# A change to a kernel

A Trainium2 kernel in Tile. Each change is traced through the code before it is run; then its result is given, and at the end why.

## The inputs

From the reference program:

~~~python
kernel_name = 'mk_seq_postln_d1_jaxref_r8_73ab13'
~~~

The reference program's inputs, by name, type and shape:

~~~text
L0_attn_x: float32 [2, 1024, 256]
L0_attn_qkv: float32 [256, 768]
L0_attn_o_proj: float32 [256, 256]
L0_attn_gamma: float32 [256]
L0_attn_beta: float32 [256]
L0_ffn_wq: float32 [256, 2048]
L0_ffn_bq: float32 [2048]
L0_ffn_wk: float32 [256, 2048]
L0_ffn_bk: float32 [2048]
L0_ffn_wv: float32 [256, 2048]
L0_ffn_bv: float32 [2048]
L0_ffn_wo: float32 [2048, 256]
L0_ffn_bo: float32 [256]
L0_ffn_ln1_w: float32 [256]
L0_ffn_ln1_b: float32 [256]
L0_ffn_ln2_w: float32 [256]
L0_ffn_ln2_b: float32 [256]
L0_ffn_w_gate: float32 [256, 4]
L0_ffn_we1: float32 [4, 256, 256]
L0_ffn_be1: float32 [4, 256]
L0_ffn_we2: float32 [4, 256, 256]
L0_ffn_be2: float32 [4, 256]
~~~

## The kernel

This version passes the check below. Parts that the changes do not touch are left out, as marked.

~~~python
import math
from collections import deque
from functools import partial
from contextlib import ExitStack
import concourse.bass as bass
import concourse.tile as tile
from concourse import mybir
from concourse.bass import ds, ts
from concourse.masks import make_identity
from concourse._compat import with_exitstack
F32 = mybir.dt.float32
AF = mybir.ActivationFunctionType
# ... lines 13 to 15 left out
P = 128
# ... lines 17 to 22 left out
def kernel_body(
# ... lines 24 to 30 left out
    wq: bass.AP,
    bq: bass.AP,
    wk: bass.AP,
# ... lines 34 to 49 left out
):
    nc = tc.nc
    B, S, D = x.shape
    DC = D // P
    NT = S // P
    NTT = B * NT
    NB = S // 512
    H = wq.shape[1] // HD
    GH = 2
    G = H // GH
    GW = GH * HD
    E, I = be1.shape
    IC = I // P
    SCALE_A = 1.0 / math.sqrt(D)
    SCALE_B = 1.0 / math.sqrt(HD)
    ctx.enter_context(tc.manual_schedule())
    const = ctx.enter_context(tc.tile_pool(name="const", bufs=1))
    wpool = ctx.enter_context(tc.tile_pool(name="wpool", bufs=1))
    work = ctx.enter_context(tc.tile_pool(name="work", bufs=2))
    small = ctx.enter_context(tc.tile_pool(name="small", bufs=4))
    bpool = ctx.enter_context(tc.tile_pool(name="bpool", bufs=2))
    ps_sc = ctx.enter_context(tc.tile_pool(name="ps_sc", bufs=2, space=PSUM))
    ps_tr = ctx.enter_context(tc.tile_pool(name="ps_tr", bufs=2, space=PSUM))
    dpool = ctx.enter_context(tc.tile_pool(name="dpool", bufs=1, space=bass.MemoryType.DRAM))
    ps_acc = ctx.enter_context(tc.tile_pool(name="ps_acc", bufs=1, space=PSUM))
    side = [0]
    def xn_tile():
        side[0] ^= 1
        return pair_sb[:, ts(side[0], 4 * D)].rearrange("p (k d) -> p k d", d=D)
# ... lines 79 to 88 left out
        ),
    )
    sections = []
    for part in vectors:
        rows, n0 = [], n_par
        for name, v in part:
            cols[name] = n_par
            rows.append((n_par - n0, v.rearrange("(c p) -> c p", p=P)))
            n_par += v.shape[0] // P
        sections.append((n0, n_par - n0, rows))
    ident = const.tile([P, P], F32, name="ident")
# ... lines 100 to 105 stand in the diff
    apool = a_ctx.enter_context(tc.tile_pool(name="apool", bufs=1))
    par_r = [
        apool.tile([n, P], F32, tag=f"par_r{k}", name="par_r")
        for k, (_, n, _) in enumerate(sections)
    ]
    lent = [const.tile([P, 3 * 512], F32, name=f"lent{b}") for b in range(B)]
    qkv_sb = lent[0].rearrange("p (c n) -> p c n", c=DC)
    op_sb, wqk, wvo = (
        lent[1][:, ts(k, DC * D)].rearrange("p (c n) -> p c n", c=DC) for k in range(3)
    )
    qkv_r = qkv.rearrange("(c p) n -> p c n", p=P)
    for k in range(0, 4, 2):
        nc.sync.dma_start(x1[:, k : k + 2, :], xr[:, k : k + 2, :])
    for w in range(3):
        nc.scalar.dma_start(qkv_sb[:, :, ts(w, D)], qkv_r[:, :, ts(w, D)])
    nc.scalar.dma_start(op_sb, o_proj.rearrange("(c p) n -> p c n", p=P))
    for k in range(4, NTT, 4):
        nc.sync.dma_start(x1[:, k : k + 4, :], xr[:, k : k + 4, :])
    eps_t = const.tile([P, 1], F32, name="eps_t")
    nc.vector.memset(eps_t[:, 0:1], EPS)
    nc.scalar.preload_act_table_set(TABLE)
    for at, v in sections[0][2]:
        nc.gpsimd.dma_start(par_r[0][at : at + v.shape[0], :], v)
    limit = const.tile([P, P], F32, name="limit")
# ... lines 130 to 136 left out
        pattern=[[-1, P]],
        channel_multiplier=1,
    )
    rank = const.tile([P, NT, E], F32, name="rank")
    for e in range(E):
        nc.gpsimd.memset(rank[:, :, e : e + 1], float(E - e))
    for at, v in sections[1][2]:
        nc.gpsimd.dma_start(par_r[1][at : at + v.shape[0], :], v)
    bo_sb = const.tile([P, D], F32, name="bo_sb")
    nc.gpsimd.dma_start(bo_sb, bo.partition_broadcast(P))
    rope_sb = const.tile([P, 2, S], F32, name="rope_sb")
# ... lines 148 to 150 left out
    par = const.tile([P, n_par], F32, name="par")
    xT = const.tile([P, DC, B * S], F32, name="xT")
    hx = const.tile([P, NTT * D], F32, name="hx")
    h = hx.rearrange("p (n d) -> p n d", d=D)
    xnT = hx.rearrange("p (b c s) -> p b c s", b=B, c=DC)
    flip = [0]
    def evacuate(dst, src):
        flip[0] ^= 1
        if flip[0]:
            nc.scalar.copy(dst, src)
        else:
            nc.vector.tensor_copy(dst, src)
    def ln_stats(mv, k, src):
        st = small.tile([P, 6], F32, tag="st", name="st")
        nc.vector.bn_stats(out=st, in_=src)
        nc.vector.bn_aggr(out=mv[:, k, :], in_=st)
    def ln_rstd(rstd, var, eps=0.0):
        nc.scalar.activation(rstd, var, AF.Ln, bias=eps)
        nc.scalar.activation(rstd, rstd, AF.Exp, scale=-0.5)
    def ln_apply(dst, src, mean, rstd, eng=nc.vector):
        eng.tensor_scalar(dst, src, mean, rstd, ALU.subtract, ALU.mult)
    def transposed(dst, xn, c, wcol, bcol):
        pt = ps_tr.tile([P, 512], F32, tag="tr", name="pt")
        for k in range(4):
            nc.tensor.transpose(pt[:, ts(k, P)], xn[:, k, ts(c, P)], ident)
        w, b = par[:, wcol + c : wcol + c + 1], par[:, bcol + c : bcol + c + 1]
        if c % 2:
# ... lines 178 to 187 stand in the diff
        nc.tensor.transpose(pt[:, :n], par_r[k], ident[:n, :n])
        nc.vector.tensor_copy(par[:, n0 : n0 + n], pt[:, :n])
        if k:
            c = cols["bq"]
            bq_par = par[:, c : c + wq.shape[1] // P]
            nc.vector.tensor_scalar(bq_par, bq_par, SCALE_B, None, ALU.mult)
    def weights_transposed(w):
        pt = ps_tr.tile([P, 512], F32, tag="tr", name="pt")
        for c in range(DC):
            for kc in range(DC):
                nc.tensor.transpose(
                    pt[:, ds(kc * D + c * P, P)],
                    qkv_sb[:, c, ds(w * D + kc * P, P)],
                    ident,
                )
        nc.scalar.copy(wT[:, w, :, :].rearrange("p c n -> p (c n)"), pt)
    def weight_product(dst, w, rhs, scale):
        pa = acc_tile()
        for m in range(DC):
            for kc in range(DC):
                nc.tensor.matmul(
                    pa[:, ts(m, D)],
                    lhsT=wT[:, w, kc, ts(m, P)],
                    rhs=rhs(kc),
                    start=(kc == 0),
                    stop=(kc == DC - 1),
                )
        nc.scalar.activation(dst.rearrange("p c n -> p (c n)"), pa, AF.Copy, scale=scale)
    mv_x = [small.tile([P, NT, 2], F32, tag=f"mvx{b}", name="mvx", bufs=1) for b in range(B)]
    rstd_x = [small.tile([P, NT], F32, tag=f"rsx{b}", name="rsx", bufs=1) for b in range(B)]
    xn0 = {}
    def a_stats(b, tiles):
        for k in tiles:
            ln_stats(mv_x[b], k, x1[:, b * NT + k, :])
        cs = slice(tiles[0], tiles[-1] + 1)
        ln_rstd(rstd_x[b][:, cs], mv_x[b][:, cs, 1], eps_t[:, 0:1])
    def a_norm(b, j):
        xn = xn_tile()
        for k in range(4):
            i = 4 * j + k
            ln_apply(
                xn[:, k, :], x1[:, b * NT + i, :], mv_x[b][:, i, 0:1], rstd_x[b][:, i : i + 1]
# ... lines 230 to 235 left out
    def a_query(b, j, m):
        pa = acc_tile()
        for c in range(DC):
            nc.tensor.matmul(
# ... lines 240 to 243 left out
                stop=(c == DC - 1),
            )
        evacuate(xT[:, m, ds(b * S + j * 512, 512)], pa)
    def a_value(b, i):
        pa = acc_tile()
        for k in range(2):
            for c in range(DC):
                nc.tensor.matmul(
                    pa[:, ts(k, D)],
# ... lines 253 to 255 left out
                    stop=(c == DC - 1),
                )
        nc.scalar.activation(
            va[b][:, i : i + 2, :].rearrange("p i d -> p (i d)"), pa, AF.Copy, scale=0.5
        )
    PR = 3
    mv_a = [small.tile([P, NT, 2], F32, tag=f"mva{b}", name="mva", bufs=1) for b in range(B)]
    def softmax_row(sc, i, later=False):
        L = (i + 1) * P
        nc.vector.tensor_tensor(sc[:, ts(i, P)], sc[:, ts(i, P)], limit, ALU.min)
        nmx = small.tile([P, 1], F32, tag="nmx", name="nmx")
        nc.vector.tensor_reduce(nmx, sc[:, :L], AX.X, ALU.max, negate=True)
        pr = work.tile([P, S], F32, tag="pr", name="pr", bufs=PR)
        sm = small.tile([P, 1], F32, tag="sm", name="sm")
        def exponential():
            nc.scalar.activation(pr[:, :L], sc[:, :L], AF.Exp, bias=nmx, accum_out=sm)
        if not later:
            exponential()
        return pr, sm, exponential
    def transposed_row(pr, i, dst):
        for c0 in range(0, i + 1, 4):
            n = min(4, i + 1 - c0)
            pt = ps_tr.tile([P, 512], F32, tag="tr", name="pt")
            for c in range(n):
                nc.tensor.transpose(pt[:, ts(c, P)], pr[:, ts(c0 + c, P)], ident)
            src = pt[:, : n * P].rearrange("p (c s) -> p c s", s=P)
            if c0:
# ... lines 283 to 290 stand in the diff
            b, i = self.b, self.i
            L = (i + 1) * P
            sc = ps_sc.tile([P, S], F32, tag="sc", name="sc")
            for n0 in range(0, L, 512):
                n = min(512, L - n0)
                for c in range(DC):
                    nc.tensor.matmul(
                        sc[:, ds(n0, n)],
                        lhsT=xT[:, c, ds(b * S + i * P, P)],
                        rhs=xnT[:, b, c, ds(n0, n)],
# ... lines 301 to 321 stand in the diff
                )
            t = x1[:, b * NT + i, :]
            nc.vector.scalar_tensor_tensor(t, pa[:, :D], self.rs, t, ALU.mult, ALU.add)
            ln_stats(mv_a[b], i, t)
            if i % 4 == 3:
                a_finish(b, i // 4)
    xn1, rr, nbs = {}, {}, {}
    def a_finish(b, j):
        var = mv_a[b][:, 4 * j : 4 * j + 4, 1]
        v = small.tile([P, 2, 4], F32, tag="vx", name="vx")
        nc.vector.tensor_scalar(v[:, 0, :], var, EPS / 4, None, ALU.add)
        nc.vector.scalar_tensor_tensor(v[:, 1, :], v[:, 0, :], EPS, var, ALU.mult, ALU.add)
        r = small.tile([P, 2, 4], F32, tag=f"rx{b}{j}", name="rx", bufs=1)
        ln_rstd(r, v)
        rr[b, j] = r
    def a_rfinish(b, j):
        r = rr[b, j]
        nb = small.tile([P, 4], F32, tag=f"nb{b}{j}", name="nb", bufs=1)
# ... lines 340 to 344 left out
    def a_apply(b, j, ks):
        r, xn = rr[b, j], xn1[b, j]
        for k in ks:
            i = 4 * j + k
            t = x1[:, b * NT + i, :]
            mean = mv_a[b][:, i, 0:1]
            ln_apply(xn[:, k, :], t, mean, r[:, 1, k : k + 1])
    def a_residual(b, i):
        t = x1[:, b * NT + i, :]
        k = i % 4
        nc.scalar.activation(
            t, t, AF.Identity, bias=nbs[b, i // 4][:, k : k + 1], scale=rr[b, i // 4][:, 0, k : k + 1]
        )
        nc.gpsimd.tensor_tensor(h[:, b * NT + i, :], t, bo_sb, ALU.add)
    def x_transposed(b, j, c):
        transposed(
            xT[:, c, ds(b * S + j * 512, 512)], xn1[b, j], c, cols["ln1_w"], cols["ln1_b"]
        )
    wg, vg, aT, qk = {}, {}, {}, {}
    def load_weights(g, names):
        eng = nc.sync if g else nc.gpsimd
        for name in names:
            if name == "wo":
                t = wpool.tile([P, GH, D], F32, tag="wo", name="wo_g")
                src = wo[ts(g, GW), :].rearrange("(c p) n -> p c n", p=P)
            else:
                t = wpool.tile([P, DC, GW], F32, tag=name, name=f"{name}_g")
                w = {"wq": wq, "wk": wk, "wv": wv}[name]
                src = w[:, ts(g, GW)].rearrange("(c p) n -> p c n", p=P)
            eng.dma_start(t, src)
            wg[name] = t
    def scale_queries():
        t = wg["wq"].rearrange("p c n -> p (c n)")
        nc.gpsimd.tensor_scalar(t, t, SCALE_B, None, ALU.mult)
# ... lines 379 to 385 stand in the diff
            eng.tensor_tensor(t[:, cs], t[:, cs], rope_sb[:, 0, cs], ALU.mult)
            nc.gpsimd.tensor_tensor(t[:, cs], t[:, cs], rot, ALU.add)
        rope_later.append(rest)
    HELP = ()
    BUFS = {"wq": 3, "wk": 4}
    def head_tile(u, name):
        if (u, name) not in qk:
            qk[u, name] = bpool.tile([P, S], F32, tag=f"T{name}", name=f"T{name}", bufs=BUFS[name])
        return qk[u, name]
    def b_project(u, name, n):
        g, b, hh = u
        bcol = cols["bq" if name == "wq" else "bk"] + g * GH + hh
        t = head_tile(u, name)
        pa = acc_tile()
        for c in range(DC):
            nc.tensor.matmul(
                pa,
                lhsT=wg[name][:, c, ts(hh, HD)],
                rhs=xT[:, c, ds(b * S + n * 512, 512)],
                start=(c == 0),
                stop=(c == DC - 1),
# ... lines 407 to 414 left out
    def x_block(b, j, k):
        return xT[:, j - 1, ds(b * S + (k - 1) * 512, 512)]
    def weight_sums(name):
        t = lpool.tile([P, 3, HD], F32, tag=f"S{name}", name="S")
        s1, s2, s4 = (t[:, k, :] for k in range(3))
        a11, a12, a21, a22 = (weight_block(name, i, j) for i in (1, 2) for j in (1, 2))
        nc.gpsimd.tensor_tensor(s1, a21, a22, ALU.add)
        nc.gpsimd.tensor_tensor(s2, s1, a11, ALU.subtract)
        nc.gpsimd.tensor_tensor(s4, a12, s2, ALU.subtract)
        nc.gpsimd.tensor_tensor(a21, a11, a21, ALU.subtract)
        sums[name] = {1: s1, 2: s2, 3: a21, 4: s4}
    def x_sums(b, n):
        t1, t2, t4 = (lent[b][:, ts(k, 512)] for k in range(3))
        b11, b12, b21, b22 = (x_block(b, j, k) for j in (1, 2) for k in (1, 2))
        out, in0, in1 = ((t1, b12, b11), (t2, b22, t1), (t4, b21, t2), (b12, b22, b12))[n]
        nc.vector.tensor_tensor(out, in0, in1, ALU.subtract)
        sums[b] = {1: t1, 2: t2, 3: b12, 4: t4}
    def seven_products(g, b, name, wide):
        st = {}
        value = name == "wv"
        heads = [(g, b, hh) for hh in range(GH)]
# ... lines 436 to 450 left out
        def bias(i):
            c = cols["bq" if name == "wq" else "bk"] + g * GH + i - 1
            return par[:, c : c + 1]
        def place(i, k):
            if value:
                return vg[g, b][:, 4 * (k - 1) : 4 * k, ts(i - 1, HD)]
            return head_tile(heads[i - 1], name)[:, ts(k - 1, 512)]
        def shaped(t):
            return t.rearrange("p (n d) -> p n d", d=HD) if value else t
        def kept(pa, i):
            t = lpool.tile([P, 512], F32, tag="part", name="part", bufs=2)
            moved(t, pa, i)
            return t
        def moved(dst, pa, i):
            if value:
                nc.scalar.copy(dst, pa)
            else:
                nc.scalar.activation(dst, pa, AF.Identity, bias=bias(i))
        def done(i, k):
            if not value:
                eng = nc.vector if (g, b) == pairs[1] and name in HELP else nc.gpsimd
                rotated(head_tile(heads[i - 1], name), ts(k - 1, 512), eng)
        def summed(i, k, pa, t):
            nc.vector.tensor_tensor(place(i, k), shaped(pa), shaped(t), ALU.add)
            done(i, k)
        def p1():
            if value:
                vg[g, b] = bpool.tile([P, NT, GW], F32, tag="vg", name="vg")
# ... lines 479 to 481 left out
            st["t1"] = kept(st["a"], 1)
        def p2():
            st["b"] = acc_tile(1 - st["k"])
            product(st["b"], weight_block(name, 1, 2), x_block(b, 2, 1), True)
            summed(1, 1, st["b"], st["t1"])
# ... lines 487 to 502 left out
        def p7():
            product(st["a"], weight_block(name, 2, 2), sums[b][4], False)
            moved(place(2, 1), shaped(st["a"]), 2)
# ... lines 506 to 510 left out
    def b_value(g, b, i):
        if (g, b) not in vg:
            vg[g, b] = bpool.tile([P, NT, GW], F32, tag="vg", name="vg")
        pa = acc_tile()
        for k in range(2):
            for c in range(DC):
                nc.tensor.matmul(
                    pa[:, ts(k, GW)],
                    lhsT=xT[:, c, ds(b * S + (i + k) * P, P)],
                    rhs=wg["wv"][:, c, :],
                    start=(c == 0),
                    stop=(c == DC - 1),
                )
        nc.vector.tensor_copy(vg[g, b][:, i : i + 2, :].rearrange("p i d -> p (i d)"), pa)
    def b_output(g, b, tiles):
        pa = acc_tile()
        for k, i in enumerate(tiles):
            for hh in range(GH):
                nc.tensor.matmul(
                    pa[:, ts(k, D)],
                    lhsT=aT[g, b][:, hh, ts(i, P)],
                    rhs=wg["wo"][:, hh, :],
                    start=(hh == 0),
                    stop=(hh == GH - 1),
# ... lines 535 to 538 left out
        nc.vector.tensor_tensor(ht, ht, pa[:, : n * D], ALU.add)
    def output_weight_sums():
        s1, s2, s4 = (scratch[:, ds(3 * 512 + k * P, P)] for k in range(3))
        a11, a12, a21, a22 = (weight_block("wo", i, j) for i in (1, 2) for j in (1, 2))
        nc.gpsimd.tensor_tensor(s1, a21, a22, ALU.add)
        nc.gpsimd.tensor_tensor(s2, s1, a11, ALU.subtract)
        nc.gpsimd.tensor_tensor(s4, a12, s2, ALU.subtract)
        nc.gpsimd.tensor_tensor(a21, a11, a21, ALU.subtract)
        sums["wo"] = {1: s1, 2: s2, 3: a21, 4: s4}
    def output_block(g, b, j, k):
        return aT[g, b][:, j - 1, ts(k - 1, 512)]
    def output_sums(g, b, n):
        t1, t2, t4 = (scratch[:, ts(k, 512)] for k in range(3))
        b11, b12, b21, b22 = (output_block(g, b, j, k) for j in (1, 2) for k in (1, 2))
        out, in0, in1 = ((t1, b12, b11), (t2, b22, t1), (b12, b22, b12), (t4, b21, t2))[n]
        nc.vector.tensor_tensor(out, in0, in1, ALU.subtract)
        sums["aT"] = {1: t1, 2: t2, 3: b12, 4: t4}
    def seven_outputs(g, b):
        st = {}
        def piece(bank_, w, x, start, i, k):
            def run():
# ... lines 560 to 577 left out
                ht = h[:, ds(b * NT + 4 * (k - 1), 4), ts(i - 1, P)]
                nc.vector.tensor_tensor(
                    ht, ht, pa.rearrange("p (n d) -> p n d", d=P), ALU.add
# ... lines 581 to 585 left out
        def B(j, k):
            return lambda: output_block(g, b, j, k)
        def S(n):
            return lambda: sums["wo"][n]
        def T(n):
            return lambda: sums["aT"][n]
        return [
            piece("a", A(1, 1), B(1, 1), True, 1, 1),
            piece("b", A(1, 2), B(2, 1), True, 1, 1),
            piece("c", S(1), T(1), True, 2, 2),
            piece("a", S(2), T(2), False, 1, 2),
            piece("c", S(4), B(2, 2), False, 1, 2),
            piece("a", S(3), T(3), False, 2, 2),
# ... lines 599 to 611 stand in the diff
    }
    LAGS = (10, 9, 8, 7, 4, 3)
    class RowB:
        def __init__(self, u, i):
            self.u, self.i = u, i
            k, j = units.index(u), i // 4
            self.blocks = U0 <= k < U1[j]
            self.parts = {}
            if i % 4 == 3:
                self.parts = PARTS.get((k, j)) or (PARTS[j] if self.blocks else {3: range(i + 1)})
        def scores(self):
            i = self.i
            L = (i + 1) * P
            qT, kT = qk[self.u, "wq"], qk[self.u, "wk"]
            sc = ps_sc.tile([P, S], F32, tag="sc", name="sc")
            for n0 in range(0, L, 512):
                n = min(512, L - n0)
                nc.tensor.matmul(
                    sc[:, ds(n0, n)],
                    lhsT=qT[:, ts(i, P)],
                    rhs=kT[:, ds(n0, n)],
                    start=True,
                    stop=True,
                )
            self.pr, self.sm, self.exponential = softmax_row(sc, i, self.blocks)
        def normalise(self):
            L = (self.i + 1) * P
            rs = small.tile([P, 1], F32, tag="rs", name="rs")
            nc.vector.reciprocal(rs, self.sm)
            if self.blocks:
                nc.scalar.activation(self.pr[:, :L], self.pr[:, :L], AF.Copy, scale=rs)
# ... lines 643 to 660 stand in the diff
            pT = pTs[self.u, j]
            transposed_row(
# ... lines 663 to 678 stand in the diff
                return
# ... lines 680 to 686 stand in the diff
            for c in part:
                r0 = max(0, c - 4 * j)
                def cut(t):
                    if self.blocks:
                        return t.rearrange("p (a i s) -> p a i s", a=4, i=4)[:, :, r0:, :]
                    return t[:, r0 * P :]
                nc.tensor.matmul(
                    cut(av),
                    lhsT=vg[g, b][:, c, ts(hh, HD)],
                    rhs=cut(pT[:, c, :]),
                    start=(c == 0),
                    stop=(c == i),
                )
            if part[-1] < i:
                return
            del pTs[self.u, j]
            bcol = cols["bv"] + g * GH + hh
            dst, src = aT[g, b][:, hh, ts(j, 512)], av
            if self.blocks:
                dst = dst.rearrange("p (i a s) -> p a i s", a=4, i=4)
                src = av.rearrange("p (a i s) -> p a i s", a=4, i=4)
            nc.scalar.activation(dst, src, AF.Identity, bias=par[:, bcol : bcol + 1])
    steps = [(RowA(b, i), []) for b in range(B) for i in range(NT)]
    A0 = B * NT
    pairs = [(0, 0), (1, 0), (1, 1), (0, 1)]
    pairs += [(g, b) for g in range(2, G - 2) for b in range(B)]
    pairs += [(g, b) for b in range(B) for g in (G - 2, G - 1)]
    units = [(g, b, hh) for g, b in pairs for hh in range(GH)]
    steps += [(RowB(u, i), []) for u in units for i in range(NT)]
    firsts, mids, ends, lates = {}, {}, {}, {}
    def at(step, f, *args):
        steps[step][1].append(lambda: f(*args))
    def first(step, f, *args):
        firsts.setdefault(step, []).append(lambda: f(*args))
    def mid(step, f, *args):
        mids.setdefault(step, []).append(lambda: f(*args))
    def end_of(step, f, *args):
        ends.setdefault(step, []).append(lambda: f(*args))
    def spread(s, pieces, counts):
        pieces = iter(pieces)
        for r, n in enumerate(counts):
            for where in ((), (mid,), (at, mid), (at, mid, end_of))[n]:
                where(s + r, next(pieces))
# ... lines 730 to 737 stand in the diff
    WIDE1 = (2, 2, 2, 1, 2, 2, 2, 1)
    J0, J1, ALL = range(4), range(4, NT), range(NT)
    weights_transposed(0)
    a_stats(0, J0)
    weights_transposed(1)
    a_norm(0, 0)
    parameters(0)
    a_stats(0, J1)
    weight_product(wqk, 0, lambda kc: wT[:, 1, kc, :], SCALE_A)
    for c in range(DC):
# ... lines 748 to 758 left out
    a_stats(1, J1)
    at(0, a_query, 0, 1, 0)
    at(1, a_query, 0, 1, 1)
    at(2, a_value, 0, 4)
    at(2, a_norm, 1, 0)
    at(3, a_value, 0, 6)
    first(4, a_transposed, 1, 0, 0)
    first(4, a_transposed, 1, 0, 1)
    at(4, parameters, 1)
    at(4, a_norm, 1, 1)
# ... lines 769 to 813 stand in the diff
    for n, t in enumerate(XS1):
        at(t, x_sums, 1, n)
    for k, (g, b) in enumerate(pairs):
        s0 = A0 + k * GH * NT
        s1 = s0 + NT
        outputs, own, keys, queries = [], [], [], []
        wide = 0 < k < len(pairs) - 1
        if k:
            if wide:
                outputs = seven_outputs(*pairs[k - 1])
                for n, t in enumerate(TS):
                    at(s1 + t, output_sums, *pairs[k - 1], n)
            else:
                outputs = [partial(b_output, *pairs[k - 1], (i,)) for i in range(NT)]
            own = seven_products(g, b, "wv", wide)
            if pairs[k - 1][0] != (pairs[k - 2][0] if k > 1 else pairs[0][0]):
                at(s0, load_weights, pairs[k - 1][0], ("wo",))
                if wide:
                    at(s0 + 4, output_weight_sums)
            elif k == 1:
                at(s0, output_weight_sums)
        if k + 1 < len(pairs):
            ng, nb = pairs[k + 1]
# ... lines 837 to 848 stand in the diff
            if queries:
                spread(s0, own + keys, WIDE0 if wide else ROWS0)
                spread(s1, queries + outputs, WIDE1)
            else:
                spread(s0, own, (1, 1, 1, 2, 2, 0, 0, 0))
# ... lines 854 to 861 stand in the diff
            f()
        if t < n:
            steps[t][0].scores()
        ready = len(rope_later)
# ... lines 866 to 896 stand in the diff
            rope_later.popleft()()
        for f in lates.get(t, []):
# ... lines 899 to 910 stand in the diff
    ]
    be2_sb = lent[1][:, ds(IC * D, E * D)].rearrange("p (e d) -> p e d", e=E)
    def load_experts():
        nc.sync.dma_start(
            we1_sb.rearrange("p e c i -> p (e c) i"), we1.rearrange("e (c p) i -> p (e c) i", p=P)
        )
        nc.sync.dma_start(wgate_sb, w_gate.rearrange("(c p) e -> p c e", p=P))
    def load_second(es):
        for e in es:
            nc.gpsimd.dma_start(we2_sb[e], we2[e].rearrange("(c p) d -> p c d", p=P))
        if E - 1 in es:
            nc.gpsimd.dma_start(be2_sb, be2.partition_broadcast(P))
    at(len(steps) - 2 * NT, load_experts)
    def x1_out(b):
        nc.scalar.dma_start(x1_dram[:, ts(b, NT), :], x1[:, ts(b, NT), :])
# ... lines 926 to 932 stand in the diff
    x2T = xT
    comb = mpool.tile([P, NTT, E], F32, name="comb")
    xn2 = {}
    mv_h = [mpool.tile([P, NT, 2], F32, tag=f"mvh{b}", name="mvh") for b in range(B)]
    rstd_h = [mpool.tile([P, NT], F32, tag=f"rsh{b}", name="rsh") for b in range(B)]
    other = []
    def table():
        if other:
            nc.scalar.preload_act_table_set(TABLE)
            other.clear()
# ... lines 943 to 949 left out
    def m_norm(b, j, eng=nc.gpsimd):
        if b:
            xn = xn_tile()
        else:
            xn = bpool.tile([P, 4, D], F32, tag=("Twk", "Twq")[j], name="xn", bufs=BUFS[("wk", "wq")[j]])
# ... lines 955 to 959 left out
    def m_residual(b, tiles):
        for k in tiles:
            ht = h[:, b * NT + k, :]
            nc.gpsimd.tensor_tensor(ht, ht, x1[:, b * NT + k, :], ALU.add)
    def m_transposed(b, j, c):
        transposed(
            x2T[:, c, ds(b * S + j * 512, 512)], xn2[b, j], c, cols["ln2_w"], cols["ln2_b"]
        )
    pgs = {}
    def gate_products(b, tiles):
        if tiles[0] == 0:
            pgs[b] = small.tile([P, NT, E], F32, tag="lg", name="lg", bufs=2)
        pg = ps_tr.tile([P, 512], F32, tag="tr", name="pg")
        for i in tiles:
            for c in range(DC):
                nc.tensor.matmul(
                    pg[:, ts(i, E)],
                    lhsT=x2T[:, c, ds(b * S + i * P, P)],
                    rhs=wgate_sb[:, c, :],
                    start=(c == 0),
                    stop=(c == DC - 1),
                )
        lo, n = tiles[0], len(tiles)
        nc.vector.tensor_copy(
            pgs[b][:, lo : lo + n, :],
            pg[:, lo * E : (lo + n) * E].rearrange("p (n e) -> p n e", e=E),
        )
    def t3(tag):
        return small.tile([P, NT, E], F32, tag=tag, name=tag, bufs=2)
    def t2(tag):
        return small.tile([P, NT], F32, tag=tag, name=tag, bufs=2)
    def wide(v):
        return v.unsqueeze(2).to_broadcast([P, NT, E])
# ... lines 993 to 1002 left out
    def gate_best(b, n):
        raw = raws[b]
        if n == 0:
            s = t2("gs")
            nc.vector.tensor_reduce(s, raw, AX.X, ALU.add)
# ... lines 1008 to 1010 left out
        else:
            nc.vector.scalar_tensor_tensor(raw, found[b, 0][1], -2.0, raw, ALU.mult, ALU.add)
# ... lines 1013 to 1026 left out
    def gate_weights(b):
        e2, w1, w2 = found[b, 2], t2("w1"), t2("w2")
        oh1, oh2 = found[b, 0][1], found[b, 1][1]
        nc.vector.tensor_scalar(w1, e2, 1.0, None, ALU.add)
# ... lines 1031 to 1035 left out
        nc.vector.tensor_tensor(cb, oh1, oh2, ALU.add)
    def m_bias(b, tiles):
        for k in tiles:
            i = b * NT + k
            for e in range(E):
                nc.vector.scalar_tensor_tensor(
                    h[:, i, :], be2_sb[:, e, :], comb[:, i, e : e + 1], h[:, i, :],
                    ALU.mult, ALU.add,
                )
    hTs = {}
    def hidden(b, j, e):
        k0 = b * NT + 4 * j
        hT = bpool.tile([P, IC, 512], F32, tag=("Twq", "Twk")[e % 2], name="hT", bufs=BUFS[("wq", "wk")[e % 2]])
        for m in range(IC):
            ph = acc_tile()
            for c in range(DC):
                nc.tensor.matmul(
                    ph,
                    lhsT=we1_sb[:, e, c, ts(m, P)],
                    rhs=x2T[:, c, ds(k0 * P, 512)],
                    start=(c == 0),
                    stop=(c == DC - 1),
# ... lines 1058 to 1062 left out
    def expert(b, j, slots):
        for n0 in range(0, len(slots), 4):
            two = slots[n0 : n0 + 4]
            if len(two) > 2 or slots[0][1] % 2:
                pe = ps_sc.tile([P, S], F32, tag="sc", name="pe")
            else:
                pe = acc_tile()
            for n, (e, k) in enumerate(two):
                for c in range(IC):
                    nc.tensor.matmul(
                        pe[:, ts(n, D)],
# ... lines 1074 to 1078 left out
            for n, (e, k) in enumerate(two):
                i = b * NT + 4 * j + k
                nc.vector.scalar_tensor_tensor(
                    h[:, i, :], pe[:, ts(n, D)], comb[:, i, e : e + 1], h[:, i, :],
                    ALU.mult, ALU.add,
# ... lines 1084 to 1088 left out
    def o_finish(b, j, ks):
# ... lines 1090 to 1093 left out
        nb = small.tile([P, 4], F32, tag="nbo", name="nb")
# ... lines 1095 to 1103 left out
        dst = out[b, ds(tiles[0] * P, n * P), :].rearrange("(n p) d -> p n d", p=P)
        nc.scalar.dma_start(dst, o[:, :n, :])
    s = A0 + (len(units) - 2) * NT
# ... lines 1107 to 1115 left out
    for n, t in enumerate(MT):
        first(s + t, m_transposed, 0, n // DC, n % DC)
    for k in range(4):
        at(s + GP0[k], gate_products, 0, (2 * k, 2 * k + 1))
    mid(s + H0, hidden, 0, 0, 0)
    at(s + GT[0], gate, 0)
    at(s + GT[1], gate_best, 0, 0)
    at(s + GT[2], gate_best, 0, 1)
    at(s + GT[3], gate_weights, 0)
    for k in range(3):
# ... lines 1126 to 1132 stand in the diff
    step(end, [])
    for i in (0, 2):
        b_output(G - 1, 1, (i, i + 1))
    m_stats(1, J0)
    step(end + 1, [lambda: all_of(0, 0, 0)])
    step(end + 2, [lambda: hidden(0, 0, 2)])
    m_rstd(1, J0)
    m_bias(0, (3,))
    for b in range(B):
        x1_back(b)
# ... lines 1143 to 1146 left out
    for c in range(DC):
# ... lines 1148 to 1153 left out
    steps[end - 1][0].output(END)
# ... lines 1155 to 1170 left out
    for c in range(DC):
# ... lines 1172 to 1227 left out
def kernel(**inputs):
# ... lines 1229 to 1236 left out
    given.append(("rope", _rope_tables(given[0][1].shape[1])))
    for name, a in given:
        arrays[f"in_{name}_dram"] = a
        args.append(nc.dram_tensor(f"in_{name}_dram", a.shape, _mybir.dt.from_np(a.dtype), kind="ExternalInput").ap())
    for i, (shape, dtype) in enumerate(_OUTS):
        dt = _mybir.dt.from_np(_np.dtype(dtype))
        args.append(nc.dram_tensor(f"out_{i}_dram", shape, dt, kind="ExternalOutput").ap())
# ... lines 1244 to 1246 left out
    got = tuple(r.results[0][f"out_{i}_dram"] for i in range(len(_OUTS)))
    return got[0]
~~~

## The check

Each version is built for the chip and then run in the instruction-level simulator with its race detector on. The run must end, and the outputs must be finite and agree with the reference within bounds. A version can fail by a data race, a semaphore race, a deadlock, NaN or inf, wrong values, a read of memory that it has not written, or a refusal by the build. The simulator fills memory that was never written with NaN and refuses most reads of bytes that still belong to an earlier tile. Tile gives a tile its slot at its first write; tiles of one tag take their slots in the order in which the code first writes them, while other ready work may be reordered; a deadlock over slots is found when the kernel is built. The race detector takes semaphore waits and drains, with what follows from them, as order. Queue order serves between TensorE's matmuls and transposes, except in the row-tile case below; on another engine it does not order a compute instruction's write after an earlier compute instruction's read, whatever the distance. It also counts as data races, when nothing orders them, two engines on one PSUM bank and 32-partition quadrant, reads included; two matmuls from different row tiles of one tiling mode into one bank and quadrant; and two Pool instructions in which different Q7 cores both read or both write the same 16 partitions, the cores being counted from each operand's start partition. A wait on an engine's compute instruction covers its earlier compute instructions. Most reads of SBUF or PSUM bytes last written under another tensor's name are refused, padding included.

## Change 1, to the kernel above

~~~diff
--- before.py
+++ after.py
@@ -100,6 +100,7 @@
     make_identity(nc, ident)
     x1 = const.tile([P, NTT, D], F32, name="x1")
     pair_sb = const.tile([P, 2 * 4 * D], F32, name="pair_sb")
+    aT_sb = const.tile([P, 2, GH, S], F32, name="aT_sb")
     x1_dram = dpool.tile([P, NTT, D], F32, name="x1_dram")
     xr = x.rearrange("b (n p) d -> p (b n) d", p=P)
     a_ctx = ExitStack()
@@ -178,10 +179,12 @@
             nc.vector.tensor_scalar(dst, pt, w, b, ALU.mult, ALU.add)
         else:
             nc.scalar.activation(dst, pt, AF.Identity, bias=b, scale=w)
-    va = [apool.tile([P, NT, D], F32, tag=f"va{b}", name="va") for b in range(B)]
-    wT = va[1].rearrange("p i d -> p (i d)")[:, : 3 * DC * D].rearrange(
-        "p (w c n) -> p w c n", w=3, c=DC
-    )
+    we1_flat = const.tile([P, E * DC * I], F32, name="we1_flat")
+    va = [
+        apool.tile([P, NT, D], F32, tag="va", name="va"),
+        we1_flat.rearrange("p (i d) -> p i d", d=D),
+    ]
+    wT = we1_flat[:, : 3 * DC * D].rearrange("p (w c n) -> p w c n", w=3, c=DC)
     def parameters(k):
         n0, n, _ = sections[k]
         pt = ps_tr.tile([P, 512], F32, tag="tr", name="pt")
@@ -283,8 +286,30 @@
                 nc.vector.tensor_copy(dst(c0, n), src)
             else:
                 nc.scalar.copy(dst(c0, n), src)
-    pTa = work.tile([P, 2, NT, P], F32, tag="pT0", name="pTa", bufs=1)
+    blocks_a = bpool.tile([P, 16 * P], F32, tag="vg", name="za"), aT_sb.rearrange(
+        "p k c s -> p (k c s)"
+    )
+    for z in blocks_a:
+        nc.gpsimd.memset(z, 0.0)
+    GP = 2
+    def pT_work(j):
+        return work.tile([P, 4 * (j + 1), 512], F32, tag=f"pT{j}", name="pT", bufs=1)
+    def blocks_of(z, pr, i):
+        n = 4 * (i + 1)
+        z = z.rearrange("p (m i s) -> p i m s", i=4, s=32)
+        nc.vector.transpose(
+            z[:, i % 4, :n, :], pr[:, : n * 32].rearrange("p (m s) -> p m s", s=32)
+        )
+    def gathered(pT, z, j, part):
+        n = 4 * (j + 1)
+        z = z.rearrange("p (c b x) -> p b c x", b=4, x=P)
+        for d in range(part * 4 // GP, (part + 1) * 4 // GP):
+            for b in range(4):
+                a = (b + d) % 4
+                nc.sync.dma_start(pT[ts(b, 32), :, ts(a, P)], z[ts(a, 32), b, :n])
+    pTa = {}
     class RowA:
+        blocks = True
         def __init__(self, b, i):
             self.b, self.i = b, i
         def scores(self):
@@ -301,21 +326,25 @@
                         start=(c == 0),
                         stop=(c == DC - 1),
                     )
-            self.pr, self.sm, _ = softmax_row(sc, i)
+            self.pr, self.sm, self.exponential = softmax_row(sc, i, True)
         def normalise(self):
-            self.rs = small.tile([P, 1], F32, tag="rsa", name="rsa")
+            self.rs = small.tile([P, 1], F32, tag="rsa", name="rsa", bufs=10)
             nc.vector.reciprocal(self.rs, self.sm)
         def transpose(self):
-            pT = pTa[:, self.i % 2]
-            transposed_row(self.pr, self.i, lambda c0, n: pT[:, c0 : c0 + n, :])
-            self.pT = pT
+            blocks_of(blocks_a[self.i // 4], self.pr, self.i)
+        def gather(self, part):
+            b, j = self.b, self.i // 4
+            if part == 0:
+                pTa[b, j] = pT_work(j)
+            gathered(pTa[b, j], blocks_a[j], j, part)
         def output(self):
             b, i = self.b, self.i
+            pT = pTa[b, i // 4].rearrange("p c (a i s) -> p c i a s", a=4, i=4)
             pa = acc_tile()
             for c in range(i + 1):
                 nc.tensor.matmul(
                     pa[:, :D],
-                    lhsT=self.pT[:, c, :],
+                    lhsT=pT[:, c, i % 4],
                     rhs=va[b][:, c, :],
                     start=(c == 0),
                     stop=(c == i),
@@ -379,7 +408,7 @@
     rope_later = deque()
     def rotated(t, cs, eng=nc.gpsimd):
         def rest():
-            rot = bpool.tile([P, 512], F32, tag="rot", name="rot")
+            rot = bpool.tile([P, 512], F32, tag="rot", name="rot", bufs=1)
             half = P // 2
             for lo, hi in ((slice(0, half), slice(half, P)), (slice(half, P), slice(0, half))):
                 nc.gpsimd.tensor_tensor(rot[lo, :], t[hi, cs], rope_sb[hi, 1, cs], ALU.mult)
@@ -599,13 +628,14 @@
             piece("a", A(2, 2), T(4), False, 2, 1),
         ]
     pTs = {}
-    blocks_sb = pair_sb, x1.rearrange("p n d -> p (n d)")
+    blocks_b = pair_sb, x1.rearrange("p n d -> p (n d)")
     NU = B * H
-    U0, U1, GP = 1, (NU - 1, NU), 2
+    U0, U1 = 0, (NU - 1, NU)
     END = 99
     PARTS = {
         0: {8: range(0, 4)},
         1: {8: range(0, 2), 9: range(2, 4), 10: range(4, 8)},
+        (0, 0): {10: range(0, 4)},
         (NU - 2, 1): {8: range(0, 4), 9: range(4, 8)},
         (NU - 1, 0): {4: range(0, 4)},
         (NU - 1, 1): {END: range(0, 8)},
@@ -643,18 +673,15 @@
             else:
                 nc.vector.tensor_scalar(self.pr[:, :L], self.pr[:, :L], rs, None, ALU.mult)
         def pT_tile(self, j):
-            shape = [P, 4 * (j + 1), 512]
             if self.u == units[-1] and j == 0:
-                return bpool.tile(shape, F32, tag="vg", name="pT")
-            return work.tile(shape, F32, tag=f"pT{j}", name="pT", bufs=1)
+                return bpool.tile([P, 4, 512], F32, tag="vg", name="pT")
+            return pT_work(j)
+        def place(self, j):
+            return (blocks_b if units.index(self.u) else blocks_a)[j]
         def transpose(self):
             i, j = self.i, self.i // 4
             if self.blocks:
-                n = 4 * (i + 1)
-                z = blocks_sb[j].rearrange("p (m i s) -> p i m s", i=4, s=32)
-                nc.vector.transpose(
-                    z[:, i % 4, :n, :], self.pr[:, : n * 32].rearrange("p (m s) -> p m s", s=32)
-                )
+                blocks_of(self.place(j), self.pr, i)
                 return
             if i % 4 == 0:
                 pTs[self.u, j] = self.pT_tile(j)
@@ -663,16 +690,10 @@
                 self.pr, i, lambda c0, n: pT[:, c0 : c0 + n, ts(i - 4 * j, P)]
             )
         def gather(self, part):
-            i, j = self.i, self.i // 4
-            n = 4 * (j + 1)
+            j = self.i // 4
             if part == 0:
                 pTs[self.u, j] = self.pT_tile(j)
-            pT = pTs[self.u, j]
-            z = blocks_sb[j].rearrange("p (c b x) -> p b c x", b=4, x=P)
-            for d in range(part * 4 // GP, (part + 1) * 4 // GP):
-                for b in range(4):
-                    a = (b + d) % 4
-                    nc.sync.dma_start(pT[ts(b, 32), :, ts(a, P)], z[ts(a, 32), b, :n])
+            gathered(pTs[self.u, j], self.place(j), j, part)
         def output(self, lag):
             part = self.parts.get(lag)
             if part is None:
@@ -680,7 +701,7 @@
             g, b, hh = self.u
             i, j = self.i, self.i // 4
             if (g, b) not in aT:
-                aT[g, b] = bpool.tile([P, GH, S], F32, tag="aT", name="aT")
+                aT[g, b] = aT_sb[:, pairs.index((g, b)) % 2]
             if part[0] == 0:
                 self.av = ps_tr.tile([P, 512], F32, tag="tr", name="av")
             pT, av = pTs[self.u, j], self.av
@@ -730,8 +751,19 @@
         assert next(pieces, None) is None
     def late(step, f, *args):
         lates.setdefault(step, []).append(lambda: f(*args))
-    XS0 = (14, 14, 15, A0 + 3)
-    XS1 = (A0 + 8, A0 + 9, A0 + 10, A0 + 11)
+    XS0 = (A0 + 1, A0 + 1, A0 + 2, A0 + 4)
+    XS1 = (A0 + 10, A0 + 11, A0 + 12, A0 + 13)
+    OUT_A = dict(zip(range(2 * NT), (8, 8, 9, 9, 12, 12, 13, 13, 16, 16, 17, 17, 20, 20, 21, 21)))
+    XT_A = (
+        (0, 0, 10, 12, 13), (0, 1, 14, 16, 16),
+        (1, 0, A0 + 2, A0 + 4, A0 + 5), (1, 1, A0 + 6, A0 + 8, A0 + 9),
+    )
+    PJ0 = (14, 14, A0 + 1, A0 + 1)
+    PJ1 = (A0 + 2, A0 + 3, A0 + 2, A0 + 3)
+    BV = (15, A0, A0 + 2, A0 + 3)
+    LW0 = (A0 + 4, A0 + 6, A0 + 5, A0 + 9)
+    ROWS00 = (0, 0, 0, 0, 0, 2, 3, 2)
+    ROWS01 = (1, 1, 1, 1, 1, 1, 1, 0)
     ROWS0 = (2, 2, 2, 2, 2, 2, 2, 0)
     TS = (1, 2, 2, 3)
     WIDE0 = (2, 2, 2, 1, 2, 2, 2, 1)
@@ -769,45 +801,33 @@
     at(5, a_query, 1, 0, 0)
     at(6, a_query, 1, 0, 1)
     at(7, a_value, 1, 0)
-    at(7, a_rfinish, 0, 0)
-    at(7, a_apply, 0, 0, range(0, 2))
-    at(8, a_apply, 0, 0, range(2, 4))
     at(8, a_value, 1, 2)
     first(8, a_transposed, 1, 1, 0)
     first(9, a_transposed, 1, 1, 1)
     at(9, a_query, 1, 1, 0)
     at(10, a_query, 1, 1, 1)
-    first(10, x_transposed, 0, 0, 0)
     at(11, a_value, 1, 4)
-    first(11, x_transposed, 0, 0, 1)
-    at(11, a_rfinish, 0, 1)
-    at(11, a_apply, 0, 1, range(0, 2))
-    at(12, a_apply, 0, 1, range(2, 4))
     at(12, a_value, 1, 6)
-    first(13, x_transposed, 0, 1, 0)
-    first(13, x_transposed, 0, 1, 1)
-    for i in range(NT):
-        late(9 + i, a_residual, 0, i)
-        late(17 + i, a_residual, 1, i)
+    for r, t in OUT_A.items():
+        mid(t, RowA.output, steps[r][0])
+    for b, j, t, t0, t1 in XT_A:
+        at(t, a_rfinish, b, j)
+        at(t, a_apply, b, j, range(0, 2))
+        at(t + 1, a_apply, b, j, range(2, 4))
+        first(t0, x_transposed, b, j, 0)
+        first(t1, x_transposed, b, j, 1)
+    for i in range(4):
+        late(12 + i, a_residual, 0, i)
+        late(16 + i, a_residual, 0, 4 + i)
+        late(20 + i, a_residual, 1, i)
+        late(24 + i // 2, a_residual, 1, 4 + i)
     load_weights(0, ("wq", "wk", "wv", "wo"))
     for k, (name, n) in enumerate((("wk", 0), ("wq", 0), ("wk", 1), ("wq", 1))):
-        at(13 + k // 2, b_project, units[0], name, n)
+        at(PJ0[k], b_project, units[0], name, n)
     for k, (name, n) in enumerate((("wk", 0), ("wk", 1), ("wq", 0), ("wq", 1))):
-        at(A0 - 1 + k // 2, b_project, units[1], name, n)
-    at(15, b_value, 0, 0, 0)
-    at(15, a_rfinish, 1, 0)
-    at(15, a_apply, 1, 0, range(0, 2))
-    at(16, a_apply, 1, 0, range(2, 4))
-    at(16, b_value, 0, 0, 2)
-    at(17, b_value, 0, 0, 4)
-    at(18, b_value, 0, 0, 6)
-    first(18, x_transposed, 1, 0, 0)
-    at(19, x_transposed, 1, 0, 1)
-    at(19, a_rfinish, 1, 1)
-    at(19, a_apply, 1, 1, range(0, 2))
-    at(20, a_apply, 1, 1, range(2, 4))
-    at(22, x_transposed, 1, 1, 0)
-    at(23, x_transposed, 1, 1, 1)
+        at(PJ1[k], b_project, units[1], name, n)
+    for k in range(4):
+        at(BV[k], b_value, 0, 0, 2 * k)
     at(9, scale_queries)
     for n, t in enumerate(XS0):
         at(t, x_sums, 0, n)
@@ -837,12 +857,12 @@
             keys = seven_products(ng, nb, "wk", wide)
             queries = seven_products(ng, nb, "wq", wide)
             if ng != g:
-                before = s0 - NT if k else s0
-                at(before, load_weights, ng, ("wk",))
-                at(before + (4 if k else 3), weight_sums, "wk")
-                at(s0, load_weights, ng, ("wq",))
-                at(s0 + 4, scale_queries)
-                at(s0 + 4, weight_sums, "wq")
+                lk, sk, lq, sq = (s0 - NT, s0 - NT + 4, s0, s0 + 4) if k else LW0
+                at(lk, load_weights, ng, ("wk",))
+                at(sk, weight_sums, "wk")
+                at(lq, load_weights, ng, ("wq",))
+                at(sq, scale_queries)
+                at(sq, weight_sums, "wq")
                 at(s1, load_weights, ng, ("wv",))
                 at(s1 + 4, weight_sums, "wv")
         if k:
@@ -854,8 +874,8 @@
                 spread(s1, outputs, (0, 2, 2, 2, 2, 0, 0, 0))
                 at(s1 + 5, load_weights, g, ("wo",))
         else:
-            spread(s0, keys, (0, 0, 0, 1, 1, 2, 2, 1))
-            spread(s1, queries, (1, 1, 1, 1, 1, 1, 1, 0))
+            spread(s0, keys, ROWS00)
+            spread(s1, queries, ROWS01)
     def step(t, fillers):
         n = len(steps)
         for f in firsts.get(t, []):
@@ -866,31 +886,23 @@
         for f in fillers:
             f()
         def is_blocks(t):
-            return A0 <= t < n and steps[t][0].blocks
+            return 0 <= t < n and steps[t][0].blocks
         if is_blocks(t):
             steps[t][0].exponential()
         if 0 <= t - 1 < n and not is_blocks(t - 1):
             steps[t - 1][0].normalise()
-        if t - 3 < A0:
-            if 0 <= t - 2:
-                steps[t - 2][0].transpose()
-            if 0 <= t - 3:
-                steps[t - 3][0].output()
-            for f in mids.get(t, []):
-                f()
-        else:
-            for lag in LAGS:
-                if A0 <= t - lag < n:
-                    steps[t - lag][0].output(lag)
-            for f in mids.get(t, []):
-                f()
-            if t - 2 < n:
-                steps[t - 2][0].transpose()
-            if is_blocks(t - 1):
-                steps[t - 1][0].normalise()
-            for k in range(GP):
-                if is_blocks(t - 2 - k) and steps[t - 2 - k][0].i % 4 == 3:
-                    steps[t - 2 - k][0].gather(k)
+        for lag in LAGS:
+            if A0 <= t - lag < n:
+                steps[t - lag][0].output(lag)
+        for f in mids.get(t, []):
+            f()
+        if 0 <= t - 2 < n:
+            steps[t - 2][0].transpose()
+        if is_blocks(t - 1):
+            steps[t - 1][0].normalise()
+        for k in range(GP):
+            if is_blocks(t - 2 - k) and steps[t - 2 - k][0].i % 4 == 3:
+                steps[t - 2 - k][0].gather(k)
         for f in ends.get(t, []):
             f()
         for _ in range(ready):
@@ -899,12 +911,10 @@
             f()
     for t in range(A0):
         step(t, steps[t][1])
-    for t in range(A0, A0 + 3):
-        step(t, steps[t][1])
     a_ctx.close()
     lpool = ctx.enter_context(tc.tile_pool(name="lpool", bufs=1))
-    we1_sb = lpool.tile([P, E, DC, I], F32, name="we1_sb")
-    scratch = we1_sb.rearrange("p e c i -> p (e c i)")
+    we1_sb = we1_flat.rearrange("p (e c i) -> p e c i", e=E, c=DC)
+    scratch = we1_flat
     wgate_sb = lpool.tile([P, DC, E], F32, name="wgate_sb")
     we2_sb = [
         lent[e // 3][:, ts(e % 3, IC * D)].rearrange("p (c d) -> p c d", c=IC) for e in range(E)
@@ -926,7 +936,7 @@
     def x1_back(b):
         nc.sync.dma_start(x1[:, ts(b, NT), :], x1_dram[:, ts(b, NT), :])
     at(A0 + 4, x1_out, 0)
-    at(A0 + 9, x1_out, 1)
+    at(A0 + 10, x1_out, 1)
     at(A0 + 28 * NT, load_second, range(3))
     at(A0 + 30 * NT + 6, load_second, (3,))
     mpool = ctx.enter_context(tc.tile_pool(name="mpool", bufs=1))
@@ -1126,7 +1136,7 @@
         at(s + 13 + k, m_bias, 0, (k,))
     at(s + 13, hidden, 0, 0, 1)
     end = len(steps)
-    for t in range(A0 + 3, end):
+    for t in range(A0, end):
         step(t, steps[t][1])
     def all_of(b, j, e):
         expert(b, j, [(e, k) for k in range(4)])
~~~

### Trace

Step 1. Hunks in order.
- `aT_sb` joins const, 2·2·1024 fp32 = 16 KiB.
- `va[1]`, `wT` move to `we1_flat` in const; `va[0]` stays in apool.
- `blocks_a` = a "vg" tile `za` plus `aT_sb`, both memset; `pT_work`, `blocks_of`, `gathered` become shared functions.
- RowA goes through DVE block transpose and sync DMA gathers; "rsa" has 10 buffers; `output` reads a 4-way view of pT.
- "rot" gets bufs=1.
- RowB: `U0` = 0, `PARTS[(0, 0)]` = {10: ...}, unit 0 uses `blocks_a`, `aT` is half of `aT_sb`.
- Timetables: XS0, XS1, OUT_A, XT_A, PJ0, PJ1, BV, LW0, ROWS00, ROWS01.
- `step` has one path; `a_ctx` closes at A0; `we1_sb` and `scratch` are views; `x1_out(1)` moves to A0+10.

Step 2. Sizes. `scratch` and the `lent` views fit D=256, NT=8, A0=16, E=4, I=256. `we1_flat` is then 4·2·256 = 2048 fp32, which is 8 rows of D, so `va[1][:, i : i + 2, :]` fits. const gains 24 KiB; bpool loses the 16 KiB of "aT" and 2 KiB of "rot"; apool and lpool each lose 8 KiB. The sum does not grow except for six small "rsa" slots.

Step 3. Does the gather give the right layout? `blocks_of` sets z[32a+r, m, i, s] = pr_i[32a+s, 32m+r]. `gathered` copies z[ts(a,32), b, c] into pT[ts(b,32), c, ts(a,P)], so pT[32b+r, c, 128a+32i+s] = pr_i[32a+s, 128c+32b+r]. `pT[:, c, i % 4]` has free order (a, s), the query index, and its partition is the key within chunk c. This matches `va[b][:, c, :]`. For j=0, z has 2048/512 = 4 chunks; for j=1, 4096/512 = 8. Both equal 4·(j+1)/4·4 as sliced.

Step 4. Are unwritten bytes gathered? Row i=0 writes m 0..3 of lane 0 only, while the gather takes all chunks. `nc.gpsimd.memset(z, 0.0)` covers both buffers under their own names, which closes it for unit 0 and RowA. `pair_sb` and `x1` are full before unit 1.

Step 5. Reuse of the blocks. za: rows 0..3 written at t=2..5, gathered at 5 and 6; rows 8..11 at 10..13, gathered at 13 and 14; unit 0 at 18..21, gathered at 21 and 22. `aT_sb` as blocks: gathered at 9–10, 17–18, 25–26. The first `aT` write comes from unit 0 row 3 at lag 10: 16+3+10 = 29. It follows 26.

Step 6. Could slots deadlock? "vg": za first, `vg[0,0]` at t=15, `vg[1,0]` near A0+16=32, after za's last read at 22. pT0: RowA b=1 read until 17, unit 0's tile from 21, read at 29; unit 1's first gather is 16+8+3+2 = 29, after the LAGS loop of that step. pT1: read until 21, then unit 0 from 25. "rsa": row 10 allocates at t=11 on row 0's slot, read at 8; row 14 at 15 on row 4's slot, read at 12; row 15 at 16 on row 5's, read at 12. No cycle among these tags.

Step 7. RowA chain. Row 3's `output` at 9 runs `a_finish(0,0)`; `a_rfinish` follows at 10, `a_apply` at 10 and 11, `x_transposed` at 12 and 13. For (0,1): 13, 14, 14–15, 16. For (1,0): 17, 18, 18–19, 20–21. For (1,1): 21, 22, 22–23, 24–25. `a_residual` starts at 12, 16, 20, 24, after each apply. It writes `h`, which shares `hx` with `xnT`; scores of b=0 end at t=7 and of b=1 at 15, so neither half is still needed. `x1_out(0)` at 20 and `x1_out(1)` at 26 follow residuals at 19 and 25.

Step 8. Projections of pair (0,0). `b_project` for unit 0 at 14 (block 0, ready at 13) and 17 (block 1, ready at 16); unit 1 at 18 and 19; `b_value` at 15, 16, 18, 19. `x_sums(0, 3)` overwrites b12 at 20, after these. `x_sums(1, 0)` at 26 follows `x_transposed(1,1)` at 25. `scale_queries` for g=0 stays at 9, before 14.

Step 9. Early pool close. `va[0]` is last read by row 7 at 13 and `par_r` by `parameters(1)` at 4. `we1_flat` as `va[1]` is last read at 21; `scratch` is first written by `output_weight_sums` at A0+16=32.

Step 10. `LW0` for k=0, ng=1: lk, sk, lq, sq = A0+4, A0+6, A0+5, A0+9. Is the wk path sound? Old wk is last read at A0+3 (`PJ1`), the new one loads at A0+4. ROWS00 = (0,0,0,0,0,2,3,2) puts two pieces at A0+5 and three at A0+6. The pieces at A0+5 are p1 and p2; p2 uses `weight_block(name, 1, 2)`, unsummed. `weight_sums` at A0+6 is appended with `at` before `spread`, so it precedes the third piece. Keys carry no scale, so lateness costs nothing here.

Step 11. Is the wq path sound in the same way? Load at lq=A0+5, after the last old read at A0+3. Then `at(sq, scale_queries)` and `at(sq, weight_sums, "wq")` fall on A0+9. The consumer is `spread(s1, queries, ROWS01)` with s1=A0+8 and ROWS01 = (1,1,1,1,1,1,1,0). In `spread`, n=1 selects `(mid,)`, so r=0 runs the first query piece in the mids of A0+8; r=1 runs the second in the mids of A0+9.
The fillers of A0+9 come one whole step after the mids of A0+8. The first piece thus multiplies `wg["wq"]` before `nc.gpsimd.tensor_scalar(t, t, SCALE_B, None, ALU.mult)` is issued. Dependency tracking keeps that program order: the multiply is held as a write after the read.
In the old code `scale_queries` was at s0+4 = A0+4, four steps ahead of A0+8.

Step 12. Does anything scale p1 later? `kept` goes to `moved`, an `AF.Identity` with bias and no scale; `summed` is a plain add; p2 uses scaled weights. The bias is already scaled in `parameters`. So block (1,1) of the query is p1 unscaled plus p2 scaled. With HD=128, SCALE_B is 0.088, so the p1 term is 11.3 times too large. p1's accumulator `st["a"]` is also carried on: p7 adds into it with start False. The return list of `seven_products` is left out, but `st["a"]` is first set in p1, and the sums do not exist at A0+8, so the first piece must use raw blocks.

Step 13. Reach. Both heads of pair (1,0) get distorted logits, through `qT` in RowB.scores, for batch 0. All values stay finite since softmax subtracts its maximum. `h` then carries the wrong attention into LN, gate and experts. The input magnitudes are not printed, so the size against the bounds is not computable here.

Step 14. Weighing. No unordered access, slot cycle or unwritten read was found. The certain fault on every schedule is step 11: the first query product of pair (1,0) reads weights one step before they are scaled. The forecast is finite but wrong values; the remaining doubt is whether two heads' error exceeds the bounds.

Verdict before the run: it gives wrong values (chance of passing: 17 in 100).

### Result

The version was refused by the build.

~~~text
AssertionError: matmul: the stationary operand (lhsT) lowers to [[2048, 128], [128, 4], [1, 32]], which must be a [K, M] pattern with exactly one free dimension (got 3 dims including the partition dim); slice or rearrange lhsT so its free dims merge (the compiler back end: "RHS AP can only have one free dimension")
  line 913, in kernel_body: step(t, steps[t][1])
  line 898, in step: f()
  line 743, in <lambda>: mids.setdefault(step, []).append(lambda: f(*args))
  line 345, in output: nc.tensor.matmul(
~~~

## Trying a fix

The matmul at line 345 takes `lhsT=pT[:, c, i % 4]`. The change's view `p c (a i s) -> p c i a s` leaves `a` at step 128 and `s` at step 1, the message's `[128, 4], [1, 32]`; 32·1 is not 128, so they cannot merge. One uniform step is needed. Writing RowA's blocks in order (s, i) puts queries at 128a + 4s + i, step 4 throughout, and leaves the gathers unchanged. RowB keeps (i, s), since its pT is the moving operand. Step 11 found a second fault: the scaling at A0+9 follows the first query piece at A0+8. Third, `ROWS00` runs p1 in the fillers of A0+5, before two `RowA.output` calls take accumulators; p7 still needs `st["a"]`. `acc_tile` is left out, so a clash is only likely.

~~~diff
--- before.py
+++ after.py
@@ -295,7 +295,7 @@
     def pT_work(j):
         return work.tile([P, 4 * (j + 1), 512], F32, tag=f"pT{j}", name="pT", bufs=1)
-    def blocks_of(z, pr, i):
+    def blocks_of(z, pr, i, inner="i s"):
         n = 4 * (i + 1)
-        z = z.rearrange("p (m i s) -> p i m s", i=4, s=32)
+        z = z.rearrange(f"p (m {inner}) -> p i m s", i=4, s=32)
         nc.vector.transpose(
             z[:, i % 4, :n, :], pr[:, : n * 32].rearrange("p (m s) -> p m s", s=32)
@@ -332,5 +332,5 @@
             nc.vector.reciprocal(self.rs, self.sm)
         def transpose(self):
-            blocks_of(blocks_a[self.i // 4], self.pr, self.i)
+            blocks_of(blocks_a[self.i // 4], self.pr, self.i, "s i")
         def gather(self, part):
             b, j = self.b, self.i // 4
@@ -340,5 +340,5 @@
         def output(self):
             b, i = self.b, self.i
-            pT = pTa[b, i // 4].rearrange("p c (a i s) -> p c i a s", a=4, i=4)
+            pT = pTa[b, i // 4].rearrange("p c (q i) -> p c i q", i=4)
             pa = acc_tile()
             for c in range(i + 1):
@@ -762,6 +762,6 @@
     PJ1 = (A0 + 2, A0 + 3, A0 + 2, A0 + 3)
     BV = (15, A0, A0 + 2, A0 + 3)
-    LW0 = (A0 + 4, A0 + 6, A0 + 5, A0 + 9)
-    ROWS00 = (0, 0, 0, 0, 0, 2, 3, 2)
+    LW0 = (A0 + 4, A0 + 6, A0 + 5, A0 + 8)
+    ROWS00 = (0, 0, 0, 0, 0, 1, 3, 3)
     ROWS01 = (1, 1, 1, 1, 1, 1, 1, 0)
     ROWS0 = (2, 2, 2, 2, 2, 2, 2, 0)
~~~

The stationary operand becomes one free dimension of 128 elements at step 4, in the query order of `x1`. Scaling in the fillers of A0+8 precedes that step's mids. `ROWS00` still sums to seven, and p1 now follows the last RowA outputs. No space is added. The remaining risks are the block transpose's output at step 4, the left-out accumulator code, and a space or slot fault that only a complete build would show. Chance of passing: 70 in 100.

The patched version passed the check.

The pass confirms that a step-4 `lhsT` is accepted and that the block transpose may write at step 4; the patched version was not run on a chip. It cures the refused operand and keeps RowA's gathers. The moves in `LW0` and `ROWS00` were not tested alone: the first rests on printed order, the second on a guess at the left-out `acc_tile`. It gives up p1's place among the fillers of A0+5.

## Why change 1 failed

The deciding rule comes from the build's message: a matmul's stationary operand must have exactly one free dimension, so its free dims have to merge into one [step, count] pair. Before the change, `lhsT=self.pT[:, c, :]` took 128 consecutive elements.

The second fault has its own rule: a read issued before an in-place update gets the old values, and dependency tracking keeps that order. Formerly `scale_queries` was issued at A0+4, ahead of the first query piece at A0+8.

On a chip. The build refuses this version, so no program exists and nothing reaches a chip.

The trace in hindsight. Step 3 holds for the values but stopped short. It wrote of `pT[:, c, i % 4]` that its "free order (a, s)" is the query index, proved which values arrive, and never asked whether a matmul accepts that pattern as `lhsT`. Anyone knowing the one-free-dimension rule could reject it there; the old `self.pT[:, c, :]` stood beside it in the diff.

Steps 11 and 12 named another fault. The order of issue is read correctly from `LW0` and `ROWS01`, but no run showed its effect, and that the first query piece is p1 on raw blocks is inferred, since the return list of `seven_products` is left out. It could not come first, since the build had already refused the matmul, so the verdict of step 14, finite but wrong values, was false. The patched version does not have it: its `LW0` puts the scaling among the fillers of A0+8, before that step's mids.

To carry over. When a change feeds a matmul's `lhsT` from a rearranged view, write out its [step, count] pairs after slicing and check that the free dims merge into one, apart from checking that the values are right.
